# A change to a kernel

A Trainium2 kernel in raw Bass. Each change is traced through the code before it is run; then its result is given, and at the end why.

## The inputs

From the reference program:

~~~python
kernel_name = 'mk_flamingo_gated_d1_seqx_r4_2a80f2'
~~~

The reference program's inputs, by name, type and shape:

~~~text
x: float32 [4, 512, 512]
itok_BxS_13_99985: int32 [4, 512]
ctx_2048: float32 [4, 512, 512]
g_xattn: float32 [1]
g_ffn: float32 [1]
L0_ffn_gate_w: float32 [2048, 512]
L0_ffn_gate_b: float32 [2048]
L0_ffn_val_w: float32 [2048, 512]
L0_ffn_val_b: float32 [2048]
L0_ffn_out_w: float32 [512, 2048]
L0_ffn_out_b: float32 [512]
~~~

## The kernel

This version passes the check below. Parts that the changes do not touch are left out, as marked.

~~~python
import concourse.bass as bass
from concourse import mybir
from contextlib import ExitStack
def gated_block(nc, x, token_ids, ctx_w, g_xattn, g_ffn, gate_w, gate_b, val_w, val_b, out_w, out_b, out):
    f32, f16, bf16 = mybir.dt.float32, mybir.dt.float16, mybir.dt.bfloat16
    i32, u32 = mybir.dt.int32, mybir.dt.uint32
    ALU, ACT, AX = mybir.AluOpType, mybir.ActivationFunctionType, mybir.AxisListType
    P = 128
    B, S, D = x.shape
    N = B * S
    E = ctx_w.shape[0]
    KD = D // P
    H = gate_w.shape[1] // KD
    TILES = N // P
    UNITS = TILES + E - 1
    COLS = N // P
    PER_EXPERT = 25000 // E
    HC = H // D
    G = H // P
    EPS = 1e-5
    MAGIC = 12582912.0
    H_SCALE, W_SCALE, GU_SCALE = 64.0, 256.0, 4.0
    QMAX = 127.0
    CEIL = MAGIC * P
    OFF = 2 * N
    XG, XT, XS = 6, 8, 3
    MEAN, RSTD, TOKEN, ROW = D, D + 1, D + 2, D + 3
    XR = 11
    EARLY = 8
    BOTH = range(EARLY, EARLY + E - 1)
    GAMMA_SLOT = (5, 10, 14)
    PAIRS = 3 * G // 2
    SUMMED = (0, 0, 2, 5, 8, 10, 13, 15, 16, 17, 18, 20, 22, 24, 24, 24, 24, 24, 24)
    ROUNDED = (0, 0, 0, 0, 0, 0, 2, 4, 6, 8, 8, 9, 10, 12, 14, 16, 20, 24, 24, 24, 24)
    SIGNED = (0, 0, 0, 0, 0, 0, 0, 1, 3, 5, 7, 8, 9, 10, 12, 14, 16, 17, 18)
    EARLY_SLOT = 15
    H_DMA = range(9, 17)
    WARM = 20
    HOT_DVE = 13
    COPIED = (1, 2, 4, 3, 5, 6)
    PIECES = E * KD // 2
    LOW_DVE = (E - 1) * KD // 2
# ... lines 43 to 45 left out
    x1_low = nc.dram_tensor("x1_low", (EARLY * P, ROW), f32, kind="Internal").ap()
    x1_high = nc.dram_tensor("x1_high", (N - EARLY * P, ROW), f32, kind="Internal").ap()
    ctx = ExitStack()
    with ctx:
        def sb(name, shape, dt):
            return ctx.enter_context(nc.sbuf_tensor(name, shape, dt))
        def sem(name):
            return ctx.enter_context(nc.semaphore(name))
        raw = sb("raw", [P, 3 * G, D], f32)
        raw_flat = raw[:, :, :].rearrange("p g d -> p (g d)")
        tern = sb("tern", [P, 3 * G, D], bf16)
# ... lines 57 to 63 left out
        def h_of(j):
            return h_next if isinstance(j, int) and j == H_DMA[-1] + 1 else h_sb[:, :]
        gu_sb = sb("gu_sb", [P, D], f32)
        turned = sb("turned", [P, 4, D], f16)
# ... lines 68 to 71 left out
        ident32 = sb("ident32", [P, P], f32)
# ... lines 73 to 81 left out
        mean_var = sb("mean_var", [P, 2, 2], f32)
        rstd = sb("rstd", [P, 2], f32)
# ... lines 84 to 97 left out
        route = scratch[:, 0:2 * D // 2]
        ge = route[:, 0:3 * COLS].rearrange("p (k c) -> p k c", k=3)
        base = route[:, 64:68]
# ... lines 101 to 103 left out
        place_m = route[:, 144:208].rearrange("p (c e) -> p c e", e=E)
        slot_f = route[:, 208:224]
        unit_a = route[:, 224:240]
        minus_row = route[:, 256:272]
        absent = route[:, 272:272 + UNITS]
        padding = route[:, 76:80]
        shift = route[:, 300:300 + 3 * UNITS].rearrange("p (k u) -> p k u", k=3)
        place_of = route[:, 360:360 + UNITS]
        exp_f = route[:, 390:390 + 3 * UNITS].rearrange("p (k u) -> p k u", k=3)
        iotas = scratch[:, 2 * D // 2:]
        iota_unit = iotas[:, 0:UNITS]
        iota_id = iotas[:, 32:32 + COLS]
        iota_place = iotas[:, 128:128 + UNITS]
        iota_minus = iotas[:, 64:128].bitcast(f16)
        iota_raised = iotas[:, 160:160 + UNITS]
        row_hot = turned[:, :, :].rearrange("p a b -> p (a b)").rearrange("p (c r) -> p c r", r=P)
        unit_hot = gu_sb[:, 0:COLS * UNITS // 2].bitcast(f16).rearrange("p (c u) -> p c u", c=COLS)
        def areas_of(region):
            at = 0
            def area(n, dt=f32):
                nonlocal at
                v = region[:, at:at + n]
                at += n
                assert at <= region.shape[1]
                return v if dt == f32 else v.bitcast(dt)
            return area
# ... lines 130 to 146 left out
        banks = ctx.enter_context(nc.psum_tensor("banks", [P, 8, D], f32))
        bank = [banks[:, i, :] for i in range(8)]
        hT_ps, a_ps, guT_ps, y_ps = bank[0:4]
        small = bank[6]
        prefix_ps = small[:, 0:(COLS + 1) * E]
        perm_ps = small[:, 128:128 + UNITS]
        gam_ps = bank[7]
        def a_of(j):
            return bank[7] if isinstance(j, int) and j == 1 else a_ps
        def hT_of(j):
            if isinstance(j, int) and j in H_DMA:
                return tuple(hT_dma[:, j % 2, i, :] for i in range(2))
            return hTs[isinstance(j, int) and j == 1]
# ... lines 160 to 163 left out
        def o_of(t):
            return {TILES - 3: bank[5], TILES - 2: bank[2], TILES - 1: bank[3]}.get(t, o_ps)
        tok_loaded, gates_loaded = sem("tok_loaded"), sem("gates_loaded")
        ctx_loaded = [sem(f"ctx_loaded{e}") for e in range(E)]
        raw_loaded = [sem(f"raw_loaded{n}") for n in range(12)]
        consts_made, consts32, consts16 = sem("consts_made"), sem("consts32"), sem("consts16")
        mask_made, prefix_done, hot_made, perm_done = sem("mask_made"), sem("prefix_done"), sem("hot_made"), sem("perm_done")
        places_read, rows_named, hot_pool = sem("places_read"), sem("rows_named"), sem("hot_pool")
        route_step, gather_ready, scatter_ready, experts_ready = (
            sem("route_step"), sem("gather_ready"), sem("scatter_ready"), sem("experts_ready"))
        named, high_ready, low_scattered = sem("named"), sem("high_ready"), sem("low_scattered")
        units_raised, place_step = sem("units_raised"), sem("place_step")
        unit_hot_made, silu_first = sem("unit_hot_made"), sem("silu_first")
        whi_made, wlo_made = sem("whi_made"), sem("wlo_made")
        tanh_made, yscale_made = sem("tanh_made"), sem("yscale_made")
        gathered = [sem(f"gathered{n}") for n in range(XG)]
        scattered = [sem(f"scattered{n}") for n in range(XS)]
        rstd_made = sem("rstd_made")
        unit_bn, unit_aggr, x1_bn, x1_stats, eps_added, tile_rstds = (
            sem("unit_bn"), sem("unit_aggr"), sem("x1_bn"), sem("x1_stats"), sem("eps_added"), sem("tile_rstds"))
        wlo_pool, w_scaled, w_copied = sem("wlo_pool"), sem("w_scaled"), sem("w_copied")
        h_turned = sem("h_turned")
        h_made, hT_done, hThi_made, hTlo_made = sem("h_made"), sem("hT_done"), sem("hThi_made"), sem("hTlo_made")
        a_done, silu_made, gu_made = sem("a_done"), sem("silu_made"), sem("gu_made")
        guT_done, guThi_made, guTlo_made = sem("guT_done"), sem("guThi_made"), sem("guTlo_made")
        y_done, x1_made = sem("y_done"), sem("x1_made")
# ... lines 190 to 201 left out
        z_turned_last = [sem(f"z_turned_last{half}") for half in range(2)]
        shift_step, shifts = sem("shift_step"), sem("shifts")
        o_done, o_made, biased, stored = sem("o_done"), sem("o_made"), sem("biased"), [sem("stored0"), sem("stored1")]
        block = ctx.enter_context(nc.Block())
        def flat(ap):
            return ap.rearrange("p a b -> p (a b)")
        @block.sync
        def _(sp):
            sp.dma_start(tok[:, :], tok_v).then_inc(tok_loaded, 16)
            def load_expert(e):
                sp.dma_start(flat(raw[:, 2 * G + KD * e:2 * G + KD * (e + 1), :]), ctx_w[e, :, :]).then_inc(ctx_loaded[e], 16)
            for e in range(E - 1):
                load_expert(e)
# ... lines 215 to 218 left out
            def gathers_landed(j):
                sp.wait_ge(gathered[j % XG], 16 * (j // XG + 1))
            def turn_h(j):
                sp.wait_ge(hTlo_made, j + 1)
                if j >= H_DMA[0] + 2:
                    sp.wait_ge(a_done, j - 1)
                sp.dma_start_transpose(hT_dma[:, j % 2, :, :].rearrange("p i (k m) -> p (i k) m", m=P), h16).then_inc(h_turned, 16)
            def load_weights(n):
                m, q = n // 4, n % 4
                if n == 8:
                    sp.wait_ge(whi_made, PIECES)
                    sp.wait_ge(w_copied, LOW_DVE)
                    sp.wait_ge(wlo_pool, PIECES - LOW_DVE)
                w = (gate_w, val_w, out_w)[m]
                sp.dma_start(flat(raw[:, m * G + 4 * q:m * G + 4 * q + 4, :]), w[:, q * H:(q + 1) * H]).then_inc(raw_loaded[n], 16)
            def stored_units(count):
                for n in range(XS):
                    sp.wait_ge(scattered[n], 16 * ((count + XS - 1 - n) // XS))
            def load_rows(t):
                if t >= XR:
                    sp.wait_ge(stored[(t - XR) % 2], 16 * ((t - XR) // 2 + 1))
                rows = x1_low[t * P:(t + 1) * P, :] if t < EARLY else x1_high[(t - EARLY) * P:(t - EARLY + 1) * P, :]
                sp.dma_start(x1_in[:, t % XR, :], rows).then_inc(x1_loaded[t % XT], 16)
            def turn_x(t):
                sp.wait_ge(xi_made, t + 1)
                if t >= 2:
                    sp.wait_ge(v_done, 2 * (t - 1))
                sp.dma_start_transpose(xiT[:, t % 2, :, :], xi).then_inc(x_turned, 16)
# ... lines 247 to 300 left out
        def _(pool):
            nc.gpsimd.memset(one[:, :], 1.0).then_inc(consts32, 1)
            nc.gpsimd.memset(mask[:, COLS, :], 0.0).then_inc(consts16, 1)
            nc.gpsimd.memset(ones16[:, :], 1.0).then_inc(consts16, 1)
            nc.gpsimd.memset(before16[:, :], 1.0).then_inc(consts_made, 1)
            pool.wait_ge(consts_made, 1)
            nc.gpsimd.affine_select(out=before16[:, :], in_=before16[:, :], compare_op=ALU.is_gt, fill=0.0,
                                    base=0, pattern=[[1, P]], channel_multiplier=-1).then_inc(consts16, 1)
            nc.gpsimd.memset(ident32[:, :], 0.0).then_inc(consts_made, 1)
            pool.wait_ge(consts_made, 2)
            nc.gpsimd.affine_select(out=ident32[:, :], in_=ident32[:, :], compare_op=ALU.not_equal, fill=1.0,
                                    base=0, pattern=[[-1, P]], channel_multiplier=1).then_inc(consts_made, 1)
            for ap, pattern, first, step in ((iota_unit, [[P, UNITS]], 0, 0), (iota_id, [[1, COLS]], 1, COLS),
                                             (iota_place, [[P, UNITS]], 0, 1), (iota_minus, [[-1, P]], 0, 0)):
                nc.gpsimd.iota(ap, pattern=pattern, base=first, channel_multiplier=step,
                               allow_small_or_imprecise_dtypes=True).then_inc(consts32, 1)
            for ap, value in ((halves[:, 0, :], -0.5), (halves[:, 1, :], EPS),
                              (magic[:, 0:1], MAGIC), (magic[:, 1:2], -MAGIC), (ones32[:, :], 1.0)):
                nc.gpsimd.memset(ap, value).then_inc(consts32, 1)
            pool.wait_ge(consts32, 2)
            nc.gpsimd.tensor_scalar(iota_raised, iota_unit, CEIL, None, ALU.add).then_inc(units_raised, 1)
            pool.wait_ge(consts_made, 3)
            nc.gpsimd.tensor_copy(ident16[:, :], ident32[:, :]).then_inc(consts16, 1)
            def gather(j):
                if j >= XG:
                    pool.wait_ge(x1_made, j - XG + 1)
                nc.gpsimd.indirect_dma_start(
                    out=xg[:, j % XG, :], out_offset=None, in_=x_rows,
                    in_offset=bass.IndirectOffsetOnAxis(ap=gather_at[:, j:j + 1], axis=0)).then_inc(gathered[j % XG], 16)
            def scatter_to(j, rows, high, scattered_to):
                nc.gpsimd.indirect_dma_start(
                    out=rows, out_offset=bass.IndirectOffsetOnAxis(ap=scatter_at[:, high, j:j + 1], axis=0),
                    in_=x1_sb[:, j % XS, :], in_offset=None, bounds_check=rows.shape[0] - 1, oob_is_err=False,
                ).then_inc(scattered_to, 16)
# ... lines 335 to 347 left out
            def scatter_places():
                pool.wait_ge(places_read, 1)
                for k in range(1, E):
                    nc.gpsimd.tensor_tensor(place_of, place_of, shift[:, k - 1, :], ALU.subtract).then_inc(place_step, 1)
                    pool.wait_ge(place_step, k)
                nc.gpsimd.tensor_copy(scatter_at[:, 0, :], place_of).then_inc(scatter_ready, 1)
            eps_adds = [0]
            def rstd_of(var, to, eps, minus_half, eps_const, made):
                nc.gpsimd.tensor_tensor(eps, var, eps_const, ALU.add).then_inc(eps_added, 1)
                eps_adds[0] += 1
                pool.wait_ge(eps_added, eps_adds[0])
                nc.gpsimd.tensor_tensor(to, eps, minus_half, ALU.pow).then_inc(made, 1)
            def unit_rstd(j):
                pool.wait_ge(unit_aggr, j + 1)
                if j >= 2:
                    pool.wait_ge(h_made, j - 1)
                n = j % 2
                rstd_of(mean_var[:, n, 1:2], rstd[:, n:n + 1], var_eps[:, 0, n:n + 1], halves[:, 0, 0:1], halves[:, 1, 0:1], rstd_made)
            rstds = [0]
            def tile_rstd(t):
                pool.wait_ge(x1_loaded[t % XT], 16 * (t // XT + 1))
                of = x1_in[:, t % XR, RSTD:RSTD + 1]
                rstd_of(of, of, var_eps[:, 1, 0:1], halves[:, 0, 0:1], halves[:, 1, 0:1], tile_rstds)
                rstds[0] += 1
                pool.wait_ge(tile_rstds, rstds[0])
                mean = x1_in[:, t % XR, MEAN:MEAN + 1]
                nc.gpsimd.tensor_scalar(mean, mean, of, -1.0, ALU.mult, ALU.mult).then_inc(shifts, 1)
# ... lines 375 to 384 left out
            def w_low(p):
                pool.wait_ge(w_scaled, p - LOW_DVE + 1)
                nc.gpsimd.tensor_tensor(flat(w_lo[:, 2 * p:2 * p + 2, :]), flat(raw[:, 2 * G + 2 * p:2 * G + 2 * p + 2, :]),
                                        flat(w_hi[:, 2 * p:2 * p + 2, :]), ALU.subtract).then_inc(wlo_pool, 1)
            def name(j):
                if j >= XS:
                    pool.wait_ge(scattered[j % XS], 16 * (j // XS))
                if j - XS in BOTH:
                    pool.wait_ge(low_scattered, 16 * (j - XS - EARLY + 1))
                nc.gpsimd.tensor_copy(x1_sb[:, j % XS, TOKEN:ROW].bitcast(u32), gather_at[:, j:j + 1]).then_inc(named, 1)
            def round_pair(p):
                m = p // (G // 2)
                if p % (G // 2) == 0:
                    pool.wait_ge(gam_made, m + 1)
                    for q in range(4):
                        pool.wait_ge(raw_loaded[4 * m + q], 16)
                w = flat(raw[:, 2 * p:2 * p + 2, :])
                nc.gpsimd.tensor_scalar(w, w, inv_gam[:, m:m + 1], magic[:, 0:1], ALU.mult, ALU.add).then_inc(rounded, 1)
            def z_pair(t, c, width=2 * D):
                pool.wait_ge(s_made, 2 * t + c + 1)
                pool.wait_ge(v_made, 2 * t + c + 1)
                nc.gpsimd.tensor_tensor(z[:, t % 2, 2 * D * c:2 * D * c + width], g_sb[:, c, 0:width],
                                        v_sb[:, c, 0:width], ALU.mult).then_inc(z_made, 1)
            pool.wait_ge(consts32, 10)
            pool.wait_ge(rows_named, 1)
            for c in range(HOT_DVE, COLS):
                nc.gpsimd.tensor_scalar(row_hot[:, c, :], iota_minus, minus_row[:, c:c + 1], iota_id[:, c:c + 1],
                                        ALU.is_equal, ALU.mult).then_inc(hot_pool, 1)
            pool.wait_ge(gather_ready, 1)
            for j in range(3):
                gather(j)
# ... lines 416 to 446 left out
            def unshift_z(t):
                pool.wait_ge(zq_made[1], t + 1)
                if t >= 1:
                    pool.wait_ge(z_turned[1], 16 * t)
                nc.gpsimd.tensor_scalar(zi[:, H // 2:H], zq[:, H // 2:H], magic[:, 1:2], one[:, 0:1],
                                        ALU.add, ALU.mult).then_inc(zi_made[1], 1)
            def add_bias(t):
                pool.wait_ge(xn_made, t + 1)
                v = x1_in[:, t % XR, 0:D]
                nc.gpsimd.tensor_tensor(v, v, bias_o, ALU.add).then_inc(biased, 1)
            def store(t):
                pool.wait_ge(o_made, t + 1)
                row_at = x1_in[:, t % XR, TOKEN:ROW].bitcast(u32)
                nc.gpsimd.indirect_dma_start(
                    out=out_rows, out_offset=bass.IndirectOffsetOnAxis(ap=row_at, axis=0),
                    in_=y_out[:, t % 2, :], in_offset=None).then_inc(stored[t % 2], 16)
# ... lines 463 to 484 left out
        def _(pe):
# ... lines 486 to 489 left out
            for s in range(1, COLS + 1):
                last = nc.tensor.matmul(prefix_ps[:, s * E:], ones16[:, :], mask_flat[:, 0:(COLS + 1 - s) * E],
                                        start=False, stop=(s == COLS))
            last.then_inc(prefix_done, 1)
            pe.wait_ge(unit_hot_made, 1)
            for c in range(COLS):
                if c < HOT_DVE:
                    pe.wait_ge(hot_made, c + 1)
                else:
                    pe.wait_ge(hot_pool, c - HOT_DVE + 1)
                last = nc.tensor.matmul(perm_ps, row_hot[:, c, :], unit_hot[:, c, :],
                                        start=(c == 0), stop=(c == COLS - 1))
            last.then_inc(perm_done, 1)
            def keep_warm(count):
                for i in range(count):
                    nc.tensor.matmul(a_ps, w_hi[:, 0, 0:P], w_hi[:, 1, :], start=True, stop=True)
            pe.wait_ge(whi_made, 1)
            keep_warm(WARM)
            def turn_h(j):
                pe.wait_ge(h_made, j + 1)
                for k in range(KD):
                    last = nc.tensor.transpose(hT_ps[:, k * P:(k + 1) * P], h_of(j)[:, k * P:(k + 1) * P], ident32[:, :])
                last.then_inc(hT_done, 1)
            def expert_of(j):
                return pe.value_load(expert_row[0:1, bass.ds(j, 1)], min_val=0, max_val=(E - 1) * KD)
            def product(acc, hi, lo, e4, low_made, experts=None, between=None):
                if experts is not None:
                    pe.wait_ge(whi_made, experts * KD // 2)
                passes = [(hi, w_hi), (hi, w_lo), (lo, w_hi)]
                if experts is not None and experts > 1:
                    passes[1:] = passes[:0:-1]
                for i, (a, w) in enumerate(passes):
                    if i == 2 and between is not None:
                        between()
                    if w is w_lo and experts is not None:
                        pe.wait_ge(wlo_made, min(experts * KD // 2, LOW_DVE))
                        if experts == E:
                            pe.wait_ge(wlo_pool, PIECES - LOW_DVE)
                    if a is lo:
                        pe.wait_ge(*low_made)
                    for k in range(KD):
                        last = nc.tensor.matmul(acc[:, :], a[:, k * P:(k + 1) * P], flat(w[:, bass.ds(e4 + k, 1), :]),
                                                start=(k == 0 and i == 0), stop=(k == KD - 1 and i == 2))
                return last
            def turn_gu(j):
                pe.wait_ge(gu_made, j + 1)
                for k in range(KD):
                    last = nc.tensor.transpose(guT_ps[:, k * P:(k + 1) * P], gu_sb[:, k * P:(k + 1) * P], ident32[:, :])
                last.then_inc(guT_done, 1)
            def sum_gamma(m):
                pe.wait_ge(abs_summed, G // 2 * (m + 1))
                pe.wait_ge(consts32, 10)
                if m:
                    pe.wait_ge(gam_made, m)
                of = slice(G // 2 * m, G // 2 * (m + 1))
                nc.tensor.matmul(gam_ps[:, of], ones32[:, :], abs_sum[:, of], start=True, stop=True).then_inc(gam_done, 1)
            def slot(j, before=True, unit=True, after=True, gamma=None, between=None):
                first = isinstance(j, int) and j == 1
                if before and not first:
                    turn_gu(j - 1)
                if unit:
                    e4 = expert_of(j)
                    if first:
                        pe.wait_ge(wlo_made, 3)
                    low_made = (hTlo_made, j + 1)
                    if isinstance(j, int) and j in H_DMA:
                        low_made = (h_turned, 16 * (j - H_DMA[0] + 1))
                        pe.wait_ge(*low_made)
                    else:
                        pe.wait_ge(hThi_made, j + 1)
                    product(a_of(j), *hT_of(j), e4, low_made,
                            j + 1 if isinstance(j, int) and j < E else None, between).then_inc(a_done, 1)
                if gamma is not None:
                    sum_gamma(gamma)
                if first:
                    turn_gu(j - 1)
                if after and not (isinstance(j, int) and j + 1 in H_DMA):
                    turn_h(j + 1)
                if before:
                    e4 = expert_of(j - 1)
                    pe.wait_ge(guThi_made, j)
                    if not (isinstance(j, int) and j == 1):
                        pe.wait_ge(x1_made, j - 1)
                    product(y_ps, guT_hi, guT_lo, e4, (guTlo_made, j)).then_inc(y_done, 1)
            turn_h(0)
            keep_warm(3)
            pe.wait_ge(experts_ready, 1)
            def turn_second():
                pe.wait_ge(hTlo_made, 1)
                turn_h(1)
            slot(0, before=False, after=False, between=turn_second)
            for j in range(1, GAMMA_SLOT[0] + 1):
# ... lines 582 to 587 left out
            def gate(t, n, c, pair, start=False):
                if not start:
                    pe.wait_ge(v_made, n - 1)
                for b in range(2):
                    for k in range(KD):
                        last = nc.tensor.matmul(ring[pair][:, b, :], flat(xiT[:, bass.ds(t % 2, 1), k, :]),
                                                tern[:, k * HC + 2 * c + b, :], start=(k == 0), stop=(k == KD - 1))
                last.then_inc(g_done, 1)
            def val(t, n, c, pair, start=False):
                if not start:
                    pe.wait_ge(g_made, n)
                for b in range(2):
                    for k in range(KD):
                        last = nc.tensor.matmul(ring[pair][:, b, :], flat(xiT[:, bass.ds(t % 2, 1), k, :]),
                                                tern[:, G + k * HC + 2 * c + b, :], start=(k == 0), stop=(k == KD - 1))
                last.then_inc(v_done, 1)
# ... lines 604 to 661 left out
        def _(act):
            act.wait_ge(consts32, 1)
            nc.scalar.activation(tanh_g[:, 0:1], one[:, :], ACT.Silu).then_inc(silu_first, 1)
            def w_high(p):
                if p % 2 == 0:
                    act.wait_ge(ctx_loaded[p // 2], 16)
                nc.scalar.activation(flat(w_hi[:, 2 * p:2 * p + 2, :]), flat(raw[:, 2 * G + 2 * p:2 * G + 2 * p + 2, :]),
                                     ACT.Copy, scale=W_SCALE).then_inc(whi_made, 1)
            def w_copy(p):
                if p == 2:
                    act.wait_ge(places_read, 1)
                elif p == 5:
                    act.wait_ge(gu_made, 2)
                elif p == 3 or p == 4:
                    act.wait_ge(wlo_made, 1 if p == 3 else 4)
                nc.scalar.activation(flat(w_pair[p]), flat(raw[:, 2 * G + 2 * p:2 * G + 2 * p + 2, :]),
                                     ACT.Copy, scale=W_SCALE).then_inc(w_copied, 1)
            def w_scale(p):
                act.wait_ge(whi_made, p + 1)
                w = flat(raw[:, 2 * G + 2 * p:2 * G + 2 * p + 2, :])
                nc.scalar.activation(w, w, ACT.Copy, scale=W_SCALE).then_inc(w_scaled, 1)
            w_high(0)
            w_high(1)
            w_copy(0)
            w_high(2)
            w_high(3)
            w_copy(1)
            w_high(4)
            w_high(5)
            w_copy(3)
            w_copy(2)
            def h_hi(j):
                if j in H_DMA:
                    act.wait_ge(h_made, j + 1)
                    if j == H_DMA[0]:
                        act.wait_ge(hT_done, j)
                    else:
                        act.wait_ge(h_turned, 16 * (j - H_DMA[0]))
                    nc.scalar.activation(h16[:, 0:D], hT_ps[:, :], ACT.Copy, scale=H_SCALE).then_inc(hThi_made, 1)
                    return
                act.wait_ge(hT_done, j + 1 if j < H_DMA[0] else j + 1 - len(H_DMA))
                nc.scalar.activation(hT_of(j)[0], hT_ps[:, :], ACT.Copy, scale=H_SCALE).then_inc(hThi_made, 1)
            def silu(j):
                act.wait_ge(a_done, j + 1)
                nc.scalar.activation(gu_sb[:, :], a_of(j)[:, :], ACT.Silu, scale=1 / (H_SCALE * W_SCALE)).then_inc(silu_made, 1)
            def gu_hi(j):
                act.wait_ge(guT_done, j + 1)
                nc.scalar.activation(guT_hi, guT_ps[:, :], ACT.Copy, scale=GU_SCALE).then_inc(guThi_made, 1)
            def sum_abs(p):
                act.wait_ge(raw_loaded[p // 2], 16)
# ... lines 712 to 718 left out
            def sign_pair(p):
                act.wait_ge(rounded, p + 1)
                nc.scalar.activation(flat(tern[:, bass.ds(2 * p, 2), :]), flat(raw[:, bass.ds(2 * p, 2), :]), ACT.Sign,
                                     bias=magic[:, 1:2]).then_inc(signed, 1)
# ... lines 723 to 726 left out
            def slot(j):
                sums = range(SUMMED[j - 1], SUMMED[j]) if j else range(0)
                signs = range(SIGNED[j - 1], SIGNED[j]) if j else range(0)
                first_sign = 0 if sums or j >= EARLY_SLOT else 1
                if j >= 1:
                    gu_hi(j - 1)
                for p in sums[:j > 1]:
                    sum_abs(p)
                for p in signs[:first_sign]:
                    sign_pair(p)
                if j == 0:
                    h_hi(1)
                    w_high(6)
                silu(j)
                if 0 < j < UNITS - 1 and j + 1 not in H_DMA:
                    h_hi(j + 1)
                if j + 2 in H_DMA:
                    h_hi(j + 2)
                if j == 0:
                    w_scale(6)
                    w_copy(4)
                if j == 1:
                    w_high(7)
                    w_copy(5)
                    w_scale(7)
                for p in sums[j > 1:]:
                    sum_abs(p)
                if j >= EARLY_SLOT + 2:
                    x_round(j - EARLY_SLOT - 2)
                    x_unshift(j - EARLY_SLOT - 2)
                if j >= EARLY_SLOT + 1:
                    norm(j - EARLY_SLOT - 1)
                for p in signs[first_sign:]:
                    sign_pair(p)
            def x_round(t):
                act.wait_ge(xs_made, t + 1)
                if not (isinstance(t, int) and t == 0):
                    act.wait_ge(xi_made, t)
                nc.scalar.activation(xq, xn, ACT.Identity, scale=flat(sc[:, bass.ds(t, 1), 2:3]),
                                     bias=magic[:, 0:1]).then_inc(xq_made, 1)
            def x_unshift(t):
                act.wait_ge(xq_made, t + 1)
                if not (isinstance(t, int) and t == 0):
                    act.wait_ge(x_turned, 16 * t)
                nc.scalar.activation(xi, xq, ACT.Identity, bias=magic[:, 1:2]).then_inc(xi_made, 1)
            def z_round(t, half, start=False):
                act.wait_ge(zs_made, t + 1)
                if not start:
                    act.wait_ge(zi_made[half], t)
                a, b = half * H // 2, (half + 1) * H // 2
                nc.scalar.activation(zq[:, a:b], flat(z[:, bass.ds(t % 2, 1), a:b]), ACT.Identity,
                                     scale=flat(sc[:, bass.ds(t, 1), 12:13]), bias=magic[:, 0:1]).then_inc(zq_made[half], 1)
            def norm(t):
                act.wait_ge(shifts, t + 1)
                if not (isinstance(t, int) and t == 0):
                    act.wait_ge(xq_made, t)
                of = flat(x1_in[:, bass.ds(t % XR, 1), :])
                nc.scalar.activation(xn, of[:, 0:D], ACT.Identity, scale=of[:, RSTD:RSTD + 1],
                                     bias=of[:, MEAN:MEAN + 1]).then_inc(xn_made, 1)
            def unshift_z(t, start=False):
                act.wait_ge(zq_made[0], t + 1)
                if not start:
                    act.wait_ge(z_turned[0], 16 * t)
                nc.scalar.activation(zi[:, 0:H // 2], zq[:, 0:H // 2], ACT.Identity, bias=magic[:, 1:2]).then_inc(zi_made[0], 1)
            def silu_gate(t, c):
                act.wait_ge(g_made, 2 * t + c + 1)
                nc.scalar.activation(g_sb[:, c, :], g_sb[:, c, :], ACT.Silu).then_inc(s_made, 1)
# ... lines 794 to 839 left out
        def _(dve):
            steps = [0]
            def then(ins):
                steps[0] += 1
                ins.then_inc(route_step, 1)
                dve.wait_ge(route_step, steps[0])
# ... lines 846 to 851 left out
            for k in range(1, E - 1):
                last = v.tensor_tensor(mask[:, 0:COLS, k], ge[:, k - 1, :], ge[:, k, :], ALU.subtract)
            last.then_inc(mask_made, 1)
            v.memset(base[:, 0:1], 0.0)
            dve.wait_ge(prefix_done, 1)
# ... lines 857 to 862 left out
            then(v.tensor_reduce(slot_f, place_m, AX.X, ALU.add))
            then(v.tensor_scalar(unit_a, slot_f, -(P - 1) / 2, CEIL, ALU.add, ALU.add))
            v.scalar_tensor_tensor(minus_row, unit_a, -CEIL, slot_f, ALU.add, ALU.subtract).then_inc(rows_named, 1)
            dve.wait_ge(consts32, 10)
            dve.wait_ge(units_raised, 1)
            v.tensor_tensor(unit_hot[:, :, :], iota_raised.unsqueeze(1).broadcast_to([P, COLS, UNITS]),
                            unit_a.unsqueeze(2).broadcast_to([P, COLS, UNITS]), ALU.is_equal).then_inc(unit_hot_made, 1)
            dve.wait_ge(rows_named, 1)
            for c in range(HOT_DVE):
                v.tensor_scalar(row_hot[:, c, :], iota_minus, minus_row[:, c:c + 1], iota_id[:, c:c + 1],
                                ALU.is_equal, ALU.mult).then_inc(hot_made, 1)
            dve.wait_ge(perm_done, 1)
            v.tensor_scalar(gather_at[:, :], perm_ps, -1.0, 0.0, ALU.add, ALU.max).then_inc(gather_ready, 1)
            then(v.tensor_scalar(exp_f[:, 0, :], iota_unit, base[:, 1:2], None, ALU.is_ge))
            for k in range(2, E):
                then(v.scalar_tensor_tensor(exp_f[:, k - 1, :], iota_unit, base[:, k:k + 1],
                                            exp_f[:, k - 2, :], ALU.is_ge, ALU.add))
            v.tensor_scalar(expert_row[:, :], exp_f[0:1, E - 2, :], float(KD), None, ALU.mult).then_inc(experts_ready, 1)
            def w_low(p):
                dve.wait_ge(whi_made, p + 1)
                dve.wait_ge(w_copied, COPIED[p])
                v.scalar_tensor_tensor(flat(w_lo[:, 2 * p:2 * p + 2, :]), flat(w_pair[p]), 1.0,
                                       flat(w_hi[:, 2 * p:2 * p + 2, :]), ALU.mult, ALU.subtract).then_inc(wlo_made, 1)
            def unit_rows(j):
                return flat(xg[:, bass.ds(j % XG, 1), :])
            def norm(j):
                dve.wait_ge(rstd_made, j + 1)
                n = j % 2
                if j in H_DMA:
                    dve.wait_ge(hTlo_made, j)
                elif j == H_DMA[-1] + 1:
                    dve.wait_ge(abs_summed, PAIRS)
                elif j == H_DMA[-1] + 2:
                    dve.wait_ge(h_turned, 16 * len(H_DMA))
                v.tensor_scalar(hT_ps[:, :] if j in H_DMA else h_of(j), unit_rows(j), mean_var[:, n, 0:1], rstd[:, n:n + 1],
                                ALU.subtract, ALU.mult).then_inc(h_made, 1)
            def unit_stats(j):
                dve.wait_ge(gathered[j % XG], j // XG * 16 + 16)
                if j:
                    dve.wait_ge(unit_aggr, j)
                v.bn_stats(bn6[:, 0, :], unit_rows(j)).then_inc(unit_bn, 1)
                dve.wait_ge(unit_bn, j + 1)
                if j >= 2:
                    dve.wait_ge(h_made, j - 1)
                v.bn_aggr(mean_var[:, j % 2, :], bn6[:, 0, :]).then_inc(unit_aggr, 1)
            def h_low(j):
                dve.wait_ge(hThi_made, j + 1)
                hi, lo = (h16[:, 0:D], h16[:, D:2 * D]) if j in H_DMA else hT_of(j)
                v.scalar_tensor_tensor(lo, hT_ps[:, :], H_SCALE, hi, ALU.mult, ALU.subtract).then_inc(hTlo_made, 1)
            def gu(j):
                dve.wait_ge(silu_made, j + 1)
                v.scalar_tensor_tensor(gu_sb[:, :], a_of(j)[:, :], 1 / (H_SCALE * W_SCALE), gu_sb[:, :],
                                       ALU.mult, ALU.mult).then_inc(gu_made, 1)
            def gu_low(j):
                dve.wait_ge(guThi_made, j + 1)
                v.scalar_tensor_tensor(guT_lo, guT_ps[:, :], GU_SCALE, guT_hi, ALU.mult, ALU.subtract).then_inc(guTlo_made, 1)
            def x1(j):
                dve.wait_ge(y_done, j + 1)
                if j >= XS:
                    dve.wait_ge(scattered[j % XS], 16 * (j // XS))
                if j - XS in BOTH:
                    dve.wait_ge(low_scattered, 16 * (j - XS - EARLY + 1))
                v.scalar_tensor_tensor(x1_sb[:, j % XS, 0:D], y_ps[:, :], y_scale[:, 0:1], xg[:, j % XG, :],
                                       ALU.mult, ALU.add).then_inc(x1_made, 1)
            def x1_bn_stats(j):
                dve.wait_ge(x1_made, j + 1)
                v.bn_stats(bn6[:, 1, :], x1_sb[:, j % XS, 0:D]).then_inc(x1_bn, 1)
            def x1_aggr(j):
                dve.wait_ge(x1_bn, j + 1)
                v.bn_aggr(x1_sb[:, j % XS, MEAN:MEAN + 2], bn6[:, 1, :]).then_inc(x1_stats, 1)
            def gamma(m):
                dve.wait_ge(gam_done, m + 1)
                v.tensor_reduce(gam_sum[:, m:m + 1], gam_ps[:, G // 2 * m:G // 2 * (m + 1)], AX.X, ALU.add).then_inc(gam_step, 1)
                dve.wait_ge(gam_step, 2 * m + 1)
                v.tensor_scalar(gam[:, m:m + 1], gam_sum[:, m:m + 1], 1 / (H * D), 1e-5, ALU.mult, ALU.max).then_inc(gam_step, 1)
                dve.wait_ge(gam_step, 2 * m + 2)
                v.reciprocal(inv_gam[:, m:m + 1], gam[:, m:m + 1]).then_inc(gam_made, 1)
            def padding_before():
                then(v.tensor_tensor(padding[:, 0:E - 1], base[:, 1:E], prefix_ps[:, COLS * E:(COLS + 1) * E - 1], ALU.subtract))
                then(v.tensor_tensor(padding[:, 0:E - 1], padding[:, 0:E - 1], base[:, 0:E - 1], ALU.subtract))
                for k in range(1, E):
                    v.tensor_scalar(shift[:, k - 1, :], iota_unit, base[:, k:k + 1], padding[:, k - 1:k], ALU.is_ge, ALU.mult)
                then(v.tensor_scalar(absent, perm_ps, 0.5, float(OFF), ALU.is_lt, ALU.mult))
                v.tensor_tensor(place_of, iota_place, absent, ALU.add).then_inc(places_read, 1)
            def high_places():
                dve.wait_ge(place_step, E - 1)
                then(v.tensor_scalar(absent, place_of, float(EARLY * P), float(OFF), ALU.is_lt, ALU.mult))
                v.scalar_tensor_tensor(scatter_at[:, 1, :], place_of, -float(EARLY * P), absent,
                                       ALU.add, ALU.add).then_inc(high_ready, 1)
# ... lines 952 to 966 left out
            def col(t, k):
                return sc[:, t, k:k + 1]
            def x_max(t):
                dve.wait_ge(xn_made, t + 1)
                v.tensor_reduce(col(t, 0), xn, AX.X, ALU.max, apply_absolute_value=True).then_inc(x_step, 1)
            def x_gamma(t):
                dve.wait_ge(x_step, 2 * t + 1)
                v.tensor_scalar(col(t, 1), col(t, 0), 1e-5, 1 / QMAX, ALU.max, ALU.mult).then_inc(x_step, 1)
            def x_scales(t):
                dve.wait_ge(x_step, 2 * t + 2)
                v.reciprocal(col(t, 2), col(t, 1)).then_inc(xs_made, 1)
                v.tensor_scalar(col(t, 3), gam[:, 0:1], col(t, 1), None, ALU.mult).then_inc(xs2_made, 1)
                v.tensor_scalar(col(t, 4), gam[:, 1:2], col(t, 1), None, ALU.mult).then_inc(xs2_made, 1)
# ... lines 980 to 988 left out
            def pre_val(t, c):
                n = 2 * t + c
                dve.wait_ge(v_done, n + 1)
                if n >= 2:
                    dve.wait_ge(z_made, n - 1)
                v.scalar_tensor_tensor(v_sb[:, c, :], flat(ring[(4 * t + 2 * c + 2) % 3 if t else 1]), col(t, 4), bias_v[:, 2 * c * D:2 * (c + 1) * D],
                                       ALU.mult, ALU.add).then_inc(v_made, 1)
            def z_max(t, c):
                dve.wait_ge(z_made, 2 * t + c + 1)
                v.tensor_reduce(col(t, 5 + c), z[:, t % 2, 2 * D * c:2 * D * (c + 1)], AX.X, ALU.max,
                                apply_absolute_value=True).then_inc(zmax_made, 1)
            def z_max_both(t):
                dve.wait_ge(zmax_made, 2 * t + 2)
                v.tensor_scalar(col(t, 9), col(t, 5), col(t, 6), 1e-5, ALU.max, ALU.max).then_inc(z_step, 1)
            def z_gamma(t):
                dve.wait_ge(z_step, 2 * t + 1)
                v.tensor_scalar(col(t, 11), col(t, 9), 1 / QMAX, None, ALU.mult).then_inc(z_step, 1)
            def z_scales(t):
                dve.wait_ge(z_step, 2 * t + 2)
                v.reciprocal(col(t, 12), col(t, 11)).then_inc(zs_made, 1)
                v.tensor_scalar(col(t, 13), col(t, 11), out_gam[:, 0:1], None, ALU.mult).then_inc(zs2_made, 1)
# ... lines 1010 to 1124 left out
_INS = ["x", "itok_BxS_13_99985", "ctx_2048", "g_xattn", "g_ffn", "L0_ffn_gate_w", "L0_ffn_gate_b",
        "L0_ffn_val_w", "L0_ffn_val_b", "L0_ffn_out_w", "L0_ffn_out_b"]
def kernel(**inputs):
# ... lines 1128 to 1132 left out
    for name in _INS:
# ... lines 1134 to 1137 left out
        elif name in ("L0_ffn_gate_w", "L0_ffn_val_w", "L0_ffn_out_w"):
# ... lines 1139 to 1141 left out
        args.append(nc.dram_tensor(f"in_{name}", a.shape, mybir.dt.from_np(a.dtype), kind="ExternalInput").ap())
    out = nc.dram_tensor("out_0", inputs["x"].shape, mybir.dt.float32, kind="ExternalOutput").ap()
# ... lines 1144 to 1146 left out
~~~

## The check

Each version is built for the chip and then run in the instruction-level simulator with its race detector on. The run must end, and the outputs must be finite and agree with the reference within bounds. A version can fail by a data race, a semaphore race, a deadlock, NaN or inf, wrong values, a read of memory that it has not written, or a refusal by the build. The simulator fills memory that was never written with NaN and refuses most reads of bytes that still belong to an earlier tile.

## Change 1, to the kernel above

~~~diff
--- before.py
+++ after.py
@@ -36,7 +36,7 @@
     EARLY_SLOT = 15
     H_DMA = range(9, 17)
     WARM = 20
-    HOT_DVE = 13
+    HOT = (0, 10, COLS)
     COPIED = (1, 2, 4, 3, 5, 6)
     PIECES = E * KD // 2
     LOW_DVE = (E - 1) * KD // 2
@@ -104,7 +104,7 @@
         place_m = route[:, 144:208].rearrange("p (c e) -> p c e", e=E)
         slot_f = route[:, 208:224]
         unit_a = route[:, 224:240]
-        minus_row = route[:, 256:272]
+        minus_row = route[:, 256:256 + COLS // 2].bitcast(f16)
         absent = route[:, 272:272 + UNITS]
         padding = route[:, 76:80]
         shift = route[:, 300:300 + 3 * UNITS].rearrange("p (k u) -> p k u", k=3)
@@ -112,11 +112,11 @@
         exp_f = route[:, 390:390 + 3 * UNITS].rearrange("p (k u) -> p k u", k=3)
         iotas = scratch[:, 2 * D // 2:]
         iota_unit = iotas[:, 0:UNITS]
-        iota_id = iotas[:, 32:32 + COLS]
         iota_place = iotas[:, 128:128 + UNITS]
-        iota_minus = iotas[:, 64:128].bitcast(f16)
         iota_raised = iotas[:, 160:160 + UNITS]
-        row_hot = turned[:, :, :].rearrange("p a b -> p (a b)").rearrange("p (c r) -> p c r", r=P)
+        minus_rows = tern[:, 0:4, :].bitcast(f16).rearrange("p g d -> p (g d)").rearrange("p (r c) -> p r c", c=COLS)
+        ids = tern[:, 4, 0:COLS * UNITS].bitcast(f16).rearrange("p (c u) -> p c u", c=COLS)
+        row_hot = turned[:, :, :].rearrange("p a b -> p (a b)").rearrange("p (r c) -> p r c", c=COLS)
         unit_hot = gu_sb[:, 0:COLS * UNITS // 2].bitcast(f16).rearrange("p (c u) -> p c u", c=COLS)
         def areas_of(region):
             at = 0
@@ -153,6 +153,7 @@
         gam_ps = bank[7]
         def a_of(j):
             return bank[7] if isinstance(j, int) and j == 1 else a_ps
+        first_hT = hT_ps[:, 0:D // 2], guT_ps[:, 0:D // 2]
         def hT_of(j):
             if isinstance(j, int) and j in H_DMA:
                 return tuple(hT_dma[:, j % 2, i, :] for i in range(2))
@@ -168,12 +169,12 @@
         raw_loaded = [sem(f"raw_loaded{n}") for n in range(12)]
         consts_made, consts32, consts16 = sem("consts_made"), sem("consts32"), sem("consts16")
         mask_made, prefix_done, hot_made, perm_done = sem("mask_made"), sem("prefix_done"), sem("hot_made"), sem("perm_done")
-        places_read, rows_named, hot_pool = sem("places_read"), sem("rows_named"), sem("hot_pool")
+        places_read, rows_named = sem("places_read"), sem("rows_named")
         route_step, gather_ready, scatter_ready, experts_ready = (
             sem("route_step"), sem("gather_ready"), sem("scatter_ready"), sem("experts_ready"))
         named, high_ready, low_scattered = sem("named"), sem("high_ready"), sem("low_scattered")
-        units_raised, place_step = sem("units_raised"), sem("place_step")
-        unit_hot_made, silu_first = sem("unit_hot_made"), sem("silu_first")
+        units_raised, place_step, tables_made = sem("units_raised"), sem("place_step"), sem("tables_made")
+        unit_hot_made, units_named, silu_first = sem("unit_hot_made"), sem("units_named"), sem("silu_first")
         whi_made, wlo_made = sem("whi_made"), sem("wlo_made")
         tanh_made, yscale_made = sem("tanh_made"), sem("yscale_made")
         gathered = [sem(f"gathered{n}") for n in range(XG)]
@@ -182,7 +183,8 @@
         unit_bn, unit_aggr, x1_bn, x1_stats, eps_added, tile_rstds = (
             sem("unit_bn"), sem("unit_aggr"), sem("x1_bn"), sem("x1_stats"), sem("eps_added"), sem("tile_rstds"))
         wlo_pool, w_scaled, w_copied = sem("wlo_pool"), sem("w_scaled"), sem("w_copied")
-        h_turned = sem("h_turned")
+        h_turned, hTlo_half = sem("h_turned"), sem("hTlo_half")
+        h_half, hT_half, hThi_half = sem("h_half"), sem("hT_half"), sem("hThi_half")
         h_made, hT_done, hThi_made, hTlo_made = sem("h_made"), sem("hT_done"), sem("hThi_made"), sem("hTlo_made")
         a_done, silu_made, gu_made = sem("a_done"), sem("silu_made"), sem("gu_made")
         guT_done, guThi_made, guTlo_made = sem("guT_done"), sem("guThi_made"), sem("guTlo_made")
@@ -202,7 +204,7 @@
         z_turned_last = [sem(f"z_turned_last{half}") for half in range(2)]
         shift_step, shifts = sem("shift_step"), sem("shifts")
         o_done, o_made, biased, stored = sem("o_done"), sem("o_made"), sem("biased"), [sem("stored0"), sem("stored1")]
-        block = ctx.enter_context(nc.Block())
+        block = ctx.enter_context(nc.Block(no_gpsimd_drain=True))
         def flat(ap):
             return ap.rearrange("p a b -> p (a b)")
         @block.sync
@@ -310,8 +312,7 @@
             pool.wait_ge(consts_made, 2)
             nc.gpsimd.affine_select(out=ident32[:, :], in_=ident32[:, :], compare_op=ALU.not_equal, fill=1.0,
                                     base=0, pattern=[[-1, P]], channel_multiplier=1).then_inc(consts_made, 1)
-            for ap, pattern, first, step in ((iota_unit, [[P, UNITS]], 0, 0), (iota_id, [[1, COLS]], 1, COLS),
-                                             (iota_place, [[P, UNITS]], 0, 1), (iota_minus, [[-1, P]], 0, 0)):
+            for ap, pattern, first, step in ((iota_unit, [[P, UNITS]], 0, 0), (iota_place, [[P, UNITS]], 0, 1)):
                 nc.gpsimd.iota(ap, pattern=pattern, base=first, channel_multiplier=step,
                                allow_small_or_imprecise_dtypes=True).then_inc(consts32, 1)
             for ap, value in ((halves[:, 0, :], -0.5), (halves[:, 1, :], EPS),
@@ -319,6 +320,10 @@
                 nc.gpsimd.memset(ap, value).then_inc(consts32, 1)
             pool.wait_ge(consts32, 2)
             nc.gpsimd.tensor_scalar(iota_raised, iota_unit, CEIL, None, ALU.add).then_inc(units_raised, 1)
+            nc.gpsimd.iota(ids, pattern=[[1, COLS], [0, UNITS]], base=1, channel_multiplier=COLS,
+                           allow_small_or_imprecise_dtypes=True).then_inc(tables_made, 1)
+            nc.gpsimd.iota(minus_rows, pattern=[[-1, P], [0, COLS]], base=0, channel_multiplier=0,
+                           allow_small_or_imprecise_dtypes=True).then_inc(tables_made, 1)
             pool.wait_ge(consts_made, 3)
             nc.gpsimd.tensor_copy(ident16[:, :], ident32[:, :]).then_inc(consts16, 1)
             def gather(j):
@@ -405,11 +410,7 @@
                 pool.wait_ge(v_made, 2 * t + c + 1)
                 nc.gpsimd.tensor_tensor(z[:, t % 2, 2 * D * c:2 * D * c + width], g_sb[:, c, 0:width],
                                         v_sb[:, c, 0:width], ALU.mult).then_inc(z_made, 1)
-            pool.wait_ge(consts32, 10)
-            pool.wait_ge(rows_named, 1)
-            for c in range(HOT_DVE, COLS):
-                nc.gpsimd.tensor_scalar(row_hot[:, c, :], iota_minus, minus_row[:, c:c + 1], iota_id[:, c:c + 1],
-                                        ALU.is_equal, ALU.mult).then_inc(hot_pool, 1)
+            pool.wait_ge(consts32, 8)
             pool.wait_ge(gather_ready, 1)
             for j in range(3):
                 gather(j)
@@ -493,11 +494,9 @@
             last.then_inc(prefix_done, 1)
             pe.wait_ge(unit_hot_made, 1)
             for c in range(COLS):
-                if c < HOT_DVE:
-                    pe.wait_ge(hot_made, c + 1)
-                else:
-                    pe.wait_ge(hot_pool, c - HOT_DVE + 1)
-                last = nc.tensor.matmul(perm_ps, row_hot[:, c, :], unit_hot[:, c, :],
+                if c in HOT:
+                    pe.wait_ge(hot_made, HOT.index(c) + 1)
+                last = nc.tensor.matmul(perm_ps, row_hot[:, :, c], unit_hot[:, c, :],
                                         start=(c == 0), stop=(c == COLS - 1))
             last.then_inc(perm_done, 1)
             def keep_warm(count):
@@ -528,6 +527,8 @@
                     if a is lo:
                         pe.wait_ge(*low_made)
                     for k in range(KD):
+                        if experts == 1 and i == 0 and k == KD // 2:
+                            pe.wait_ge(hThi_made, 1)
                         last = nc.tensor.matmul(acc[:, :], a[:, k * P:(k + 1) * P], flat(w[:, bass.ds(e4 + k, 1), :]),
                                                 start=(k == 0 and i == 0), stop=(k == KD - 1 and i == 2))
                 return last
@@ -538,7 +539,7 @@
                 last.then_inc(guT_done, 1)
             def sum_gamma(m):
                 pe.wait_ge(abs_summed, G // 2 * (m + 1))
-                pe.wait_ge(consts32, 10)
+                pe.wait_ge(consts32, 8)
                 if m:
                     pe.wait_ge(gam_made, m)
                 of = slice(G // 2 * m, G // 2 * (m + 1))
@@ -555,6 +556,8 @@
                     if isinstance(j, int) and j in H_DMA:
                         low_made = (h_turned, 16 * (j - H_DMA[0] + 1))
                         pe.wait_ge(*low_made)
+                    elif isinstance(j, int) and j == 0:
+                        pe.wait_ge(hThi_half, 1)
                     else:
                         pe.wait_ge(hThi_made, j + 1)
                     product(a_of(j), *hT_of(j), e4, low_made,
@@ -571,10 +574,16 @@
                     if not (isinstance(j, int) and j == 1):
                         pe.wait_ge(x1_made, j - 1)
                     product(y_ps, guT_hi, guT_lo, e4, (guTlo_made, j)).then_inc(y_done, 1)
-            turn_h(0)
+            for half, made, done in ((0, h_half, hT_half), (1, h_made, hT_done)):
+                pe.wait_ge(made, 1)
+                for k in range(KD // 2):
+                    last = nc.tensor.transpose(first_hT[half][:, k * P:(k + 1) * P],
+                                               h_of(0)[:, (half * KD // 2 + k) * P:(half * KD // 2 + k + 1) * P], ident32[:, :])
+                last.then_inc(done, 1)
             keep_warm(3)
             pe.wait_ge(experts_ready, 1)
             def turn_second():
+                pe.wait_ge(hTlo_half, 1)
                 pe.wait_ge(hTlo_made, 1)
                 turn_h(1)
             slot(0, before=False, after=False, between=turn_second)
@@ -683,9 +692,9 @@
             w_high(0)
             w_high(1)
             w_copy(0)
+            w_copy(1)
             w_high(2)
             w_high(3)
-            w_copy(1)
             w_high(4)
             w_high(5)
             w_copy(3)
@@ -698,6 +707,12 @@
                     else:
                         act.wait_ge(h_turned, 16 * (j - H_DMA[0]))
                     nc.scalar.activation(h16[:, 0:D], hT_ps[:, :], ACT.Copy, scale=H_SCALE).then_inc(hThi_made, 1)
+                    return
+                if j == 0:
+                    for half, done, made in ((0, hT_half, hThi_half), (1, hT_done, hThi_made)):
+                        act.wait_ge(done, 1)
+                        nc.scalar.activation(hT_of(0)[0][:, half * D // 2:(half + 1) * D // 2], first_hT[half], ACT.Copy,
+                                             scale=H_SCALE).then_inc(made, 1)
                     return
                 act.wait_ge(hT_done, j + 1 if j < H_DMA[0] else j + 1 - len(H_DMA))
                 nc.scalar.activation(hT_of(j)[0], hT_ps[:, :], ACT.Copy, scale=H_SCALE).then_inc(hThi_made, 1)
@@ -863,14 +878,18 @@
             then(v.tensor_reduce(slot_f, place_m, AX.X, ALU.add))
             then(v.tensor_scalar(unit_a, slot_f, -(P - 1) / 2, CEIL, ALU.add, ALU.add))
             v.scalar_tensor_tensor(minus_row, unit_a, -CEIL, slot_f, ALU.add, ALU.subtract).then_inc(rows_named, 1)
-            dve.wait_ge(consts32, 10)
+            dve.wait_ge(consts32, 8)
             dve.wait_ge(units_raised, 1)
             v.tensor_tensor(unit_hot[:, :, :], iota_raised.unsqueeze(1).broadcast_to([P, COLS, UNITS]),
-                            unit_a.unsqueeze(2).broadcast_to([P, COLS, UNITS]), ALU.is_equal).then_inc(unit_hot_made, 1)
+                            unit_a.unsqueeze(2).broadcast_to([P, COLS, UNITS]), ALU.is_equal).then_inc(units_named, 1)
             dve.wait_ge(rows_named, 1)
-            for c in range(HOT_DVE):
-                v.tensor_scalar(row_hot[:, c, :], iota_minus, minus_row[:, c:c + 1], iota_id[:, c:c + 1],
-                                ALU.is_equal, ALU.mult).then_inc(hot_made, 1)
+            dve.wait_ge(tables_made, 2)
+            for n, (a, b) in enumerate(zip(HOT, HOT[1:])):
+                v.tensor_tensor(row_hot[:, :, a:b], minus_rows[:, :, a:b],
+                                minus_row[:, a:b].unsqueeze(1).broadcast_to([P, P, b - a]), ALU.is_equal).then_inc(hot_made, 1)
+                if n == 0:
+                    dve.wait_ge(units_named, 1)
+                    v.tensor_tensor(unit_hot[:, :, :], unit_hot[:, :, :], ids, ALU.mult).then_inc(unit_hot_made, 1)
             dve.wait_ge(perm_done, 1)
             v.tensor_scalar(gather_at[:, :], perm_ps, -1.0, 0.0, ALU.add, ALU.max).then_inc(gather_ready, 1)
             then(v.tensor_scalar(exp_f[:, 0, :], iota_unit, base[:, 1:2], None, ALU.is_ge))
@@ -894,6 +913,11 @@
                     dve.wait_ge(abs_summed, PAIRS)
                 elif j == H_DMA[-1] + 2:
                     dve.wait_ge(h_turned, 16 * len(H_DMA))
+                if j == 0:
+                    for a, made in ((0, h_half), (D // 2, h_made)):
+                        v.tensor_scalar(h_of(0)[:, a:a + D // 2], unit_rows(0)[:, a:a + D // 2], mean_var[:, n, 0:1], rstd[:, n:n + 1],
+                                        ALU.subtract, ALU.mult).then_inc(made, 1)
+                    return
                 v.tensor_scalar(hT_ps[:, :] if j in H_DMA else h_of(j), unit_rows(j), mean_var[:, n, 0:1], rstd[:, n:n + 1],
                                 ALU.subtract, ALU.mult).then_inc(h_made, 1)
             def unit_stats(j):
@@ -906,6 +930,12 @@
                     dve.wait_ge(h_made, j - 1)
                 v.bn_aggr(mean_var[:, j % 2, :], bn6[:, 0, :]).then_inc(unit_aggr, 1)
             def h_low(j):
+                if j == 0:
+                    for half, hi_made, made in ((0, hThi_half, hTlo_half), (1, hThi_made, hTlo_made)):
+                        dve.wait_ge(hi_made, 1)
+                        hi, lo = (of[:, half * D // 2:(half + 1) * D // 2] for of in hT_of(0))
+                        v.scalar_tensor_tensor(lo, first_hT[half], H_SCALE, hi, ALU.mult, ALU.subtract).then_inc(made, 1)
+                    return
                 dve.wait_ge(hThi_made, j + 1)
                 hi, lo = (h16[:, 0:D], h16[:, D:2 * D]) if j in H_DMA else hT_of(j)
                 v.scalar_tensor_tensor(lo, hT_ps[:, :], H_SCALE, hi, ALU.mult, ALU.subtract).then_inc(hTlo_made, 1)
~~~

### Trace

1. The diff in order.
 - `HOT_DVE = 13` becomes `HOT = (0, 10, COLS)`.
 - `minus_row` becomes f16 over 8 words of `route`.
 - `iota_id` and `iota_minus` go. `minus_rows` takes `tern` rows 0-3, `ids` takes row 4, and `row_hot` is laid out (r c).
 - `first_hT` names halves of banks 0 and 2.
 - Semaphores: `hot_pool` goes; `tables_made`, `units_named`, `hTlo_half`, `h_half`, `hT_half` and `hThi_half` arrive.
 - The Block gets `no_gpsimd_drain=True`.
 - Pool: two iotas removed, two added, `consts32` target 10 becomes 8, its `row_hot` loop goes.
 - PE: new waits and operands in the perm loop, a split transpose of unit 0, a mid-pass wait in `product`, and one more wait in `turn_second`.
 - ACT: `w_copy(1)` moves earlier; `h_hi(0)` is split.
 - DVE: new one-hot build; `norm(0)` and `h_low(0)` are split.

2. Sizes. The slices give COLS = 16, E = 4, UNITS = 19, D = 512, KD = 4, G = 16. `tern[:, 0:4, :]` holds 4*512 = 2048 two-byte elements, and 128*16 = 2048. `ids` needs 16*19 = 304 of the 512 in row 4. `minus_row` covers words 256-263 of `route`; `absent` starts at 272. `turned` holds 2048 elements, as `row_hot` needs. All views fit.

3. Does f16 hold the values? `ids` is 16*p + c + 1, at most 16*127 + 15 + 1 = 2048, exact in f16. `minus_rows` runs from 0 to -127. For `minus_row`, CEIL is 1.5*2^30, where fp32 spacing is 128, so `unit_a` - CEIL is 128 times the unit and subtracting the slot leaves -row, in -127..0. All exact. A zero of either sign compares equal.

4. Is the product the same? Before, `row_hot` carried the id and `unit_hot` was 0/1. Now `row_hot[p, r, c]` is 0/1 and `unit_hot[p, c, u]` is multiplied by `ids[p, c, u]`. The contraction over p and the sum over c give the same id at (row, unit). At most one term is nonzero, so the fp32 sum is exact.

5. Perm waits. DVE order is: `unit_hot` compare (`units_named` 1), wait `rows_named` 1, wait `tables_made` 2, `row_hot` columns 0-9 (`hot_made` 1), wait `units_named` 1, multiply (`unit_hot_made` 1), columns 10-15 (`hot_made` 2). PE waits `unit_hot_made` 1; at c = 0 `hot_made` 1; at c = 9 nothing; at c = 10, `HOT.index(10) + 1` = 2. At c = 15 nothing further is needed; `COLS` = 16 is never a c. Each slice is written before it is read. The in-place multiply has its read-after-write wait, which the Trainium skill's VectorE page requires on one engine. `minus_row` is behind `rows_named`.

6. Operand legality. The DVE shapes are [128, 128, 10] and [128, 128, 6], with a zero-step middle dimension on the broadcast; both inputs start at partition 0. The stationary `row_hot[:, :, c]` has 128 columns at a step of 16 elements, partitions from dim 0. The iota patterns `[[1, 16], [0, 19]]` and `[[-1, 128], [0, 16]]` match their views, and Pool touches only SBUF.

7. `consts32`: one memset, two iotas, five memsets, total 8. The printed waits for all of them ask 8. Pool's wait for 2 still covers `one` and `iota_unit`. Could a left-out line still ask for 10? The printed lines show none; nothing is assumed about the rest.

8. Who else touches `tern` rows 0-4? The printed writer is `sign_pair`, first due at slot 7, behind `rounded`. `round_pair(0)` waits `gam_made` 1, which DVE raises long after its table reads, so that overwrite is ordered. Does `w_pair` or the output of `sum_abs` lie there? Their definitions are left out. `sum_abs` begins at slot 2, which is after `a_done`, hence after the perm matmuls and the table reads. `w_pair[0]` or `w_pair[1]` inside these rows would collide early; this cannot be told from the printed lines.

9. Pool's removed loop also removed its wait on `rows_named`. Pool next waits `gather_ready`, raised later by DVE after `perm_done`, so nothing it relied on is lost. `turned` and `gu_sb` are reused only after PE has passed the perm matmuls: ACT's half copies wait on transposes issued after them.

10. `w_copy(1)` earlier. It reads raw piece 1, from expert 0, whose `ctx_loaded[0]` the preceding `w_high(0)` waited for. The copy order stays 0, 1, 3, 2, 4, 5, so COPIED = (1, 2, 4, 3, 5, 6) still holds. The only ordering lost is behind `ctx_loaded[1]`, which protects raw, not a destination. No cycle arises, since `w_copy(1)` has no wait.

11. Unit 0, first direction. DVE writes h columns 0-255 (`h_half`), then 256-511 (`h_made`). PE waits each and transposes chunks 0, 1 into bank 0 and 2, 3 into bank 2. ACT waits `hT_half` and reads bank 0 while PE writes bank 2. DVE's first half waits `hThi_half` and reads bank 0 while ACT reads bank 2; its second half waits `hThi_made`. Does any pair of engines meet in one bank? None: each handover in a bank has a semaphore, so no `PSUM_COLLISION` as the Trainium skill's PSUM page describes.

12. Product of slot 0. `experts` is 1, so the pass order is unchanged: hi*w_hi, hi*w_lo, lo*w_hi. PE waits `hThi_half`, runs k = 0, 1, waits `hThi_made` 1 at k = 2, then k = 2, 3. `between` at i = 2 waits `hTlo_half` and `hTlo_made` before `turn_h(1)` overwrites bank 0. Y products pass no `experts`, so no extra wait reaches them.

13. Bank 2 reuse. `turn_gu(0)` writes all of `guT_ps` in slot 1. PE has by then passed `hThi_made` 1 and `hTlo_made` 1, the last readers of the borrowed half. Closed.

14. Counts. `h_made`, `hT_done`, `hThi_made` and `hTlo_made` still rise once for unit 0, so every later j + 1 target holds. `h_low(0)` passing `hThi_made` implies `hT_done`, so both halves of `h_sb` have been transposed before DVE continues. The deadlock check on the chain gather, norm halves, transposes, hi, product, low, `turn_h(1)` finds each step ahead of its waiter; `h_hi(1)` precedes `silu(0)` and gets its transpose inside slot 0's product.

15. `no_gpsimd_drain=True`. Could stores outlive the block? The final waits on `stored` lie in left-out lines. The Trainium skill ties DMA completion to the full semaphore increment, and `store` carries 16 per transfer, so waits rather than a drain should decide this. The flag's acceptance by the builder is not shown. Six semaphores are added and one removed.

16. Weighing. Arithmetic, perm waits, the PSUM halves and the counts all close. The riskiest new access is the pair of iotas writing `tern` and their DVE reads; `dve.wait_ge(tables_made, 2)` closes the read, and the later overwrite is ordered through `gam_made`. What remains is unseen aliasing of `tern` and the Block flag, neither of which is shown to fail. The forecast is a pass.

Verdict before the run: it passes the check (chance of passing: 84 in 100).

### Result

The version passed the check. It also gave the right result on a Trainium2 chip.

## Why change 1 passed

A near version failed with a data race:

~~~text
PsumBankConflict: PSUM bank conflict (core 0): Activation READ(banks) and the earlier PE WRITE(banks) both use PSUM bank 0, partitions 0-31, and nothing orders them: the earlier instruction is PE instruction #57 and engine Activation is only synchronized with PE instructions through #55.
Prior Instruction I-1036 :  PE Matmult out=[dt.float32@banks_set+384:[[4096, 128], [1, 128]]] in=[dt.float32@ident32_set:[[128, 128], [1, 128]], dt.float32@h_sb_set+384:[[512, 128], [1, 128]]] start_tensor_calc=True stop_tensor_calc=True is_transpose=True tile_size=(128, 128) tile_position=(0, 0)  update:S[hT_done]++1
[cut]
~~~

From that version to this one:

~~~diff
--- before.py
+++ after.py
@@ -154,4 +154,5 @@
         def a_of(j):
             return bank[7] if isinstance(j, int) and j == 1 else a_ps
+        first_hT = hT_ps[:, 0:D // 2], guT_ps[:, 0:D // 2]
         def hT_of(j):
             if isinstance(j, int) and j in H_DMA:
@@ -183,5 +184,5 @@
             sem("unit_bn"), sem("unit_aggr"), sem("x1_bn"), sem("x1_stats"), sem("eps_added"), sem("tile_rstds"))
         wlo_pool, w_scaled, w_copied = sem("wlo_pool"), sem("w_scaled"), sem("w_copied")
-        h_turned = sem("h_turned")
+        h_turned, hTlo_half = sem("h_turned"), sem("hTlo_half")
         h_half, hT_half, hThi_half = sem("h_half"), sem("hT_half"), sem("hThi_half")
         h_made, hT_done, hThi_made, hTlo_made = sem("h_made"), sem("hT_done"), sem("hThi_made"), sem("hTlo_made")
@@ -505,10 +506,6 @@
             keep_warm(WARM)
             def turn_h(j):
-                first = isinstance(j, int) and j == 0
-                pe.wait_ge(*((h_half, 1) if first else (h_made, j + 1)))
+                pe.wait_ge(h_made, j + 1)
                 for k in range(KD):
-                    if first and k == KD // 2:
-                        last.then_inc(hT_half, 1)
-                        pe.wait_ge(h_made, 1)
                     last = nc.tensor.transpose(hT_ps[:, k * P:(k + 1) * P], h_of(j)[:, k * P:(k + 1) * P], ident32[:, :])
                 last.then_inc(hT_done, 1)
@@ -578,8 +575,14 @@
                         pe.wait_ge(x1_made, j - 1)
                     product(y_ps, guT_hi, guT_lo, e4, (guTlo_made, j)).then_inc(y_done, 1)
-            turn_h(0)
+            for half, made, done in ((0, h_half, hT_half), (1, h_made, hT_done)):
+                pe.wait_ge(made, 1)
+                for k in range(KD // 2):
+                    last = nc.tensor.transpose(first_hT[half][:, k * P:(k + 1) * P],
+                                               h_of(0)[:, (half * KD // 2 + k) * P:(half * KD // 2 + k + 1) * P], ident32[:, :])
+                last.then_inc(done, 1)
             keep_warm(3)
             pe.wait_ge(experts_ready, 1)
             def turn_second():
+                pe.wait_ge(hTlo_half, 1)
                 pe.wait_ge(hTlo_made, 1)
                 turn_h(1)
@@ -707,8 +710,8 @@
                     return
                 if j == 0:
-                    act.wait_ge(hT_half, 1)
-                    nc.scalar.activation(hT_of(0)[0][:, 0:D // 2], hT_ps[:, 0:D // 2], ACT.Copy, scale=H_SCALE).then_inc(hThi_half, 1)
-                    act.wait_ge(hT_done, 1)
-                    nc.scalar.activation(hT_of(0)[0][:, D // 2:D], hT_ps[:, D // 2:D], ACT.Copy, scale=H_SCALE).then_inc(hThi_made, 1)
+                    for half, done, made in ((0, hT_half, hThi_half), (1, hT_done, hThi_made)):
+                        act.wait_ge(done, 1)
+                        nc.scalar.activation(hT_of(0)[0][:, half * D // 2:(half + 1) * D // 2], first_hT[half], ACT.Copy,
+                                             scale=H_SCALE).then_inc(made, 1)
                     return
                 act.wait_ge(hT_done, j + 1 if j < H_DMA[0] else j + 1 - len(H_DMA))
@@ -928,4 +931,10 @@
                 v.bn_aggr(mean_var[:, j % 2, :], bn6[:, 0, :]).then_inc(unit_aggr, 1)
             def h_low(j):
+                if j == 0:
+                    for half, hi_made, made in ((0, hThi_half, hTlo_half), (1, hThi_made, hTlo_made)):
+                        dve.wait_ge(hi_made, 1)
+                        hi, lo = (of[:, half * D // 2:(half + 1) * D // 2] for of in hT_of(0))
+                        v.scalar_tensor_tensor(lo, first_hT[half], H_SCALE, hi, ALU.mult, ALU.subtract).then_inc(made, 1)
+                    return
                 dve.wait_ge(hThi_made, j + 1)
                 hi, lo = (h16[:, 0:D], h16[:, D:2 * D]) if j in H_DMA else hT_of(j)
~~~

The riskiest place is unit 0, which is now split so that PE transposes the second half while ACT already reads the first. What keeps it right is `first_hT = hT_ps[:, 0:D // 2], guT_ps[:, 0:D // 2]`: the halves lie in bank 0 and bank 2.

The near version wrote all four chunks to `hT_ps`. It raised `hT_half` after chunk 1, and ACT then read `hT_ps[:, 0:D // 2]`. The message names PE #57, a transpose to `banks` + 384 that updates `hT_done`, so it is chunk 3. ACT was ordered only through #55, which is likely chunk 1. The columns are disjoint, but the bank and quadrant are the same.

The deciding rule is stated by the message and by the Trainium skill's PSUM page: two engines must be ordered per bank and 32-partition quadrant, not per address. The page counts ACT against DVE too.

In this version chunks 2 and 3 go to bank 2. DVE's first low half waits for `hThi_half` and reads bank 0 while ACT may read bank 2; its second half waits for `hThi_made`. Bank 0 is rewritten by `turn_h(1)` only after `hTlo_half` and `hTlo_made`. Bank 2 is rewritten by `turn_gu(0)`, later on PE. The product's wait for `hThi_made` at `k == KD // 2` covers the second high half.

The trace in hindsight. The forecast was right. Step 11 decided it, with steps 12 and 13 closing the reuse of both banks. Steps 8 and 9 rested partly on left-out lines: the definitions of `w_pair` and `hTs`, and the body of `sum_abs`. Step 7 left open a hidden wait for 10, and step 15 left open the final waits and the builder's acceptance of `no_gpsimd_drain=True`. The pass shows that the build accepts the flag, that no hidden wait hangs the run, and that the simulator finds no race on `tern`. The right result on the chip is a separate observation; it does not prove every order there.

To carry over. When a PSUM handover between engines is split into halves so that one half is written while the other is read, check that the halves lie in different banks (or quadrants), and that every later writer of each bank waits for its last reader.
